# A change to a kernel

A Trainium2 kernel in raw Bass. Each change is traced through the code before it is run; then its result is given, and at the end why.

## The inputs

From the reference program:

~~~python
kernel_name = 'mk_dlrm_tower_d1_rec_r8_b3a1e7'
~~~

The reference program's inputs, by name, type and shape:

~~~text
dense_ctx: float32 [512, 16]
ids: int32 [512, 26]
tbl_0: float32 [12500, 32]
tbl_1: float32 [1250, 32]
tbl_2: float32 [1250, 32]
tbl_3: float32 [1000, 32]
tbl_4: float32 [12500, 32]
tbl_5: float32 [1000, 32]
tbl_6: float32 [1250, 32]
tbl_7: float32 [1250, 32]
tbl_8: float32 [1000, 32]
tbl_9: float32 [12500, 32]
tbl_10: float32 [1000, 32]
tbl_11: float32 [12500, 32]
tbl_12: float32 [125000, 32]
tbl_13: float32 [1000, 32]
tbl_14: float32 [12500, 32]
tbl_15: float32 [125000, 32]
tbl_16: float32 [12500, 32]
tbl_17: float32 [1000, 32]
tbl_18: float32 [1000, 32]
tbl_19: float32 [125000, 32]
tbl_20: float32 [125000, 32]
tbl_21: float32 [12500, 32]
tbl_22: float32 [1000, 32]
tbl_23: float32 [125000, 32]
tbl_24: float32 [125000, 32]
tbl_25: float32 [12500, 32]
W_top1: float32 [272, 512]
b_top1: float32 [512]
W_top2: float32 [512, 256]
b_top2: float32 [256]
W_top3: float32 [256, 1]
L0_rec_W1: float32 [128, 26, 26]
L0_rec_b1: float32 [128]
L0_rec_W2: float32 [128, 128, 26]
L0_rec_b2: float32 [128]
~~~

## The kernel

This version passes the check below.

~~~python
from contextlib import ExitStack
import concourse.bass as bass
from concourse import mybir
from concourse.alu_op_type import AluOpType as ALU
F32 = mybir.dt.float32
BF16 = mybir.dt.bfloat16
I32 = mybir.dt.int32
ACT = mybir.ActivationFunctionType
AX = mybir.AxisListType
P = 128
NF = 26
NH = NF // 2
K = 32
B = 512
G = B // P
NT = P // 4
PARTS = ((0, NH), (NH, NF - 2), (NF - 2, NF))
Q1 = (NH + 1) // 2
Q2 = NH - Q1
NIN = NH + Q1 * (Q1 - 1) // 2 + Q2 * (Q2 - 1) // 2
SGL = NIN
ONE = SGL + NH
HALF = 64
ACR = HALF
NX = Q1 * Q2
MC = ACR + NX
assert ONE + 2 == HALF
BLK = 4
NB = NT // BLK
XBLK = 8
TB = NB + NT // XBLK
LW = 2 * (HALF + NX)
L3_AT = 1
OH_AT = (4, 6)
WARM_CTX, WARM_VA = 9, 7
RING = 3
MIX = NX + NH * NH
PR = NIN + NX + NIN + 1
PR_ACROSS, PR_OWN, PR_ONE = NIN, NIN + NX, PR - 1
GR = NH * NF + NH * NH
GCH = (127, 128, 126, 126)
GC = len(GCH)
GOFF = tuple(sum(GCH[:i]) for i in range(GC))
assert sum(GCH) == GR and GOFF[2] <= NH * NF and GCH[2] == GCH[3]
H = 128
CTX = 16
SLOTS = P // CTX
CTX_SLOTS = ("hi", "mid", "lo", None, "hi", "mid", "hi", None)
D1, D2 = 512, 256
OH = (3, 5, 8, 10)
OH_G = 1
OCT = 8
OR = 1000 // OCT
M1, M2 = D1 // P, D2 // P
def inner_pairs():
    at, out = NH, []
    for q_first, q_end in ((0, Q1), (Q1, NH)):
        for p in range(q_first, q_end - 1):
            n = q_end - 1 - p
            out.append((at, p, p + 1, n))
            at += n
    assert at == NIN
    return out
def build(nc, a, y):
    with ExitStack() as ctx:
        def sb(name, shape, dt=F32):
            return ctx.enter_context(nc.sbuf_tensor(name, shape, dt))
        def sem(name):
            return ctx.enter_context(nc.semaphore(name))
        idx = sb("idx", [P, G, NF], I32)
        emb = sb("emb", [P, G, NF * K])
        l = sb("l", [P, NT, LW])
        R = sb("r", [P, NT, 4, NF])
        t_in = sb("t_in", [P, NF, P])
        t_ac = sb("t_ac", [P, NH, P])
        gram = sb("gram", [P, GC, P])
        ident = sb("ident", [P, P])
        w1 = sb("w1", [P, NF, NF])
        w2_room = sb("w2_room", [P, NF * PR])
        prod = w2_room[:, :].rearrange("p (j w) -> p j w", w=PR)
        w2t = sb("w2t", [P, NF, H])
        w1s = sb("w1s", [P, 2 * PR + MIX + NX])
        w1p = [w1s[:, 0:PR], w1s[:, PR + MIX + NX:]]
        w1x = [w1s[:, PR:PR + NX], w1s[:, PR + MIX:PR + MIX + NX]]
        w1ab = w1s[:, PR + NX:PR + MIX].rearrange("p (u v) -> p u v", v=NH)
        w1_of = [w1s[:, 0:PR + MIX], w1s[:, PR + NX:]]
        w1g = sb("w1g", [P, GR])
        mix = sb("mix", [P, NF, MIX])
        vh_in = sb("vh_in", [P, NF, P])
        vh_ac = sb("vh_ac", [P, NH, MC])
        v_in = sb("v_in", [P, NF, H])
        v_ac = sb("v_ac", [P, NH, H])
        wg = sb("wg", [P, GC, H])
        rows = sb("rows", [10, P])
        cols = sb("cols", [P, 10])
        kb = sb("kb", [P, 2])
        ctx_in = sb("ctx_in", [P, G, CTX])
        ctx_part = sb("ctx_part", [P, G, CTX], BF16)
        ctx_rest = [sb(f"ctx_rest{i}", [P, G, CTX]) for i in range(2)]
        ctx_x = sb("ctx_x", [P, G, SLOTS, CTX])
        ctx_t = sb("ctx_t", [P, G, P], BF16)
        wt1 = sb("wt1", [P, 2, D1])
        wt1c_in = sb("wt1c_in", [P, D1])
        wt1c_mid = sb("wt1c_mid", [P, D1], BF16)
        wt1c_rest = [sb("wt1c_rest", [P, D1]), wt1c_in]
        wt1c = sb("wt1c", [P, D1], BF16)
        wt2 = sb("wt2", [P, M1, D2])
        z = sb("z", [P, 2, P])
        h1 = sb("h1", [P, M1, P])
        h2 = sb("h2", [P, M2, P])
        yrow = sb("yrow", [1, B])
        octet = sb("octet", [P, len(OH), B - OH_G * P], I32)
        onehot = octet[:, :, :].bitcast(F32)
        small_tbl = sb("small_tbl", [P, len(OH), OCT * K])
        place_in = sb("place_in", [P, G - OH_G, len(OH)], I32)
        place = sb("place", [P, G - OH_G, len(OH)])
        mask = sb("mask", [P, G - OH_G, len(OH), OCT])
        iota_p = sb("iota_p", [P, 1], I32)
        iota_pf = sb("iota_pf", [P, 1])
        iota_a = sb("iota_a", [P, OCT], I32)
        iota_af = sb("iota_af", [P, OCT])
        masked = ctx_x[:, :, :, :].rearrange("p g s c -> p (g s c)").rearrange("p (f a d) -> p f a d", f=2, a=OCT)
        gram_dram = nc.dram_tensor("gram_scratch", [GR, P], F32, kind="Internal").ap()
        ring = [ctx.enter_context(nc.psum_tensor(f"ring{i}", [P, 512], F32)) for i in range(RING)]
        sg = [ctx.enter_context(nc.psum_tensor(f"sg_{x}", [P, 512], F32)) for x in "ab"]
        sgt = [bank[:, 0:NT * NH].rearrange("p (t f) -> p t f", f=NH) for bank in sg]
        zp = [None, ctx.enter_context(nc.psum_tensor("z2p", [P, 512], F32))[:, 0:P]]
        h1p = ctx.enter_context(nc.psum_tensor("h1p", [P, M1, P], F32))
        h2y = ctx.enter_context(nc.psum_tensor("h2y", [P, 4, P], F32))
        h2p, yp = [h2y[:, m, :] for m in range(M2)], h2y[0:1, M2, :]
        h2_tail, y_tail = [h1p[:, 0, :], h2p[1]], zp[1][0:1, :]
        ids_in = sem("ids_in")
        w2_in = sem("w2_in")
        w1_in = sem("w1_in")
        rows_in = sem("rows_in")
        ctx_loaded = sem("ctx_loaded")
        wt_in = sem("wt_in")
        wt1c_loaded = sem("wt1c_loaded")
        gathered = [[sem(f"gathered{g}_{c}") for c in range(3)] for g in range(G)]
        part_in = sem("part_in")
        ident_step = sem("ident_step")
        ctx_split = sem("ctx_split")
        wt1c_split = sem("wt1c_split")
        pre_done = sem("pre_done")
        pre_out = sem("pre_out")
        w1_ready = sem("w1_ready")
        vh_mixed = sem("vh_mixed")
        vh_ready = sem("vh_ready")
        zeroed = sem("zeroed")
        gap_zeroed = sem("gap_zeroed")
        singles = sem("singles")
        singles_out = sem("singles_out")
        r_ready = sem("r_ready")
        pairs = sem("pairs")
        t_done = sem("t_done")
        t_out = sem("t_out")
        gram_a_stored = sem("gram_a_stored")
        gram_b_stored = sem("gram_b_stored")
        gram_in = sem("gram_in")
        z2_done = sem("z2_done")
        z1_done = sem("z1_done")
        z1_ready = sem("z1_ready")
        z2_ready = sem("z2_ready")
        h1_done = sem("h1_done")
        h1_ready = sem("h1_ready")
        h2_done = sem("h2_done")
        h2_ready = sem("h2_ready")
        y_done = sem("y_done")
        y_ready = sem("y_ready")
        y_out = sem("y_out")
        octet_in = sem("octet_in")
        place_loaded = sem("place_loaded")
        small_in = sem("small_in")
        iota_ready = sem("iota_ready")
        octet_step = sem("octet_step")
        onehot_ready = sem("onehot_ready")
        picked = sem("picked")
        masked_ready = sem("masked_ready")
        picked_out = sem("picked_out")
        kb_ready = sem("kb_ready")
        def cut(count, most):
            return [(j, min(most, count - j)) for j in range(0, count, most)]
        pre = [("ctx", 0, 0), ("small", 0, 0)]
        pre += [("mix", x, 1) for x in range(NF)]
        pre += [("wg", 0, 0)]
        EARLY = len(pre)
        pre += [("v_ac", j, n) for j, n in cut(NH, 4)]
        LATE = len(pre)
        pre += [("v_in", j, n) for j, n in cut(NH, 4)]
        LATER = len(pre)
        pre += [("v_in", NH + j, n) for j, n in cut(NH, 4)]
        at = {b: n for n, b in enumerate(pre)}
        turns = [("pre", n) for n in range(EARLY)] + [("t", n) for n in range(TB)]
        def picks(g):
            return [("oh", (g - OH_G) * 2 + k) for k in range(2)] if OH_G <= g < G else []
        turns += [("pre", n) for n in range(EARLY, LATE)] + picks(1)
        turns += [("pre", n) for n in range(LATE, len(pre))] + [("z1", 0)]
        for g in range(1, G):
            for n in range(TB):
                turns += [("t", TB * g + n)]
                if n in OH_AT and picks(g + 1):
                    turns += [picks(g + 1)[OH_AT.index(n)]]
            turns += [("z1", g)]
        turn_of = {t: i for i, t in enumerate(turns)}
        def bank_of(kind, n):
            return ring[turn_of[kind, n] % RING]
        def bank_free(kind, n):
            i = turn_of[kind, n] - RING
            if i < 0:
                return None
            old, m = turns[i]
            return {"pre": pre_out, "t": t_out, "z1": z1_ready, "oh": picked_out}[old], m + 1
        h1_tail = [bank[:, 0:P] for bank in ring if bank is not bank_of("z1", G - 1)] + [bank[:, 0:P] for bank in sg]
        MIX_OUT = [at[("mix", NH - 1, 1)] + 1, at[("mix", NF - 1, 1)] + 1]
        def rows_of(g, f0, f1):
            return sum(not (g >= OH_G and f in OH) for f in range(f0, f1))
        def lc(c, col, n):
            o = c * HALF + col if col < HALF else 2 * HALF + c * NX + col - HALF
            return l[:, :, o:o + n]
        def vcol(c, js, col, n):
            if col < HALF:
                return vh_in[:, js, c * HALF + col:c * HALF + col + n]
            return vh_ac[:, js, c * HALF + col - HALF:c * HALF + col - HALF + n]
        block = ctx.enter_context(nc.Block())
        @block.sync
        def _(sp):
            sp.dma_start(idx[:, :, :], a["ids"].rearrange("(g p) f -> p g f", p=P)).then_inc(ids_in, 16)
            sp.dma_start(w2t[:, :, :], a["L0_rec_W2"]).then_inc(w2_in, 16)
            sp.dma_start(w1[:, :, :], a["L0_rec_W1"]).then_inc(w1_in, 16)
            sp.dma_start(wt1[:, :, :], a["W_top1"][0:2 * P, :].rearrange("(c p) n -> p c n", p=P)).then_inc(wt_in, 16)
            for s in range(SLOTS):
                sp.dma_start(wt1c_in[s * CTX:(s + 1) * CTX, :], a["W_top1"][2 * P:2 * P + CTX, :]).then_inc(wt1c_loaded, 16)
            sp.dma_start(wt2[:, :, :], a["W_top2"].rearrange("(c p) n -> p c n", p=P)).then_inc(wt_in, 16)
            sp.dma_start(octet[0:OR, :, :], a["octet_ids"]).then_inc(octet_in, 16)
            sp.dma_start(place_in[:, :, :], a["place_ids"]).then_inc(place_loaded, 16)
            for i, f in enumerate(OH):
                sp.dma_start(small_tbl[0:OR, i, :], a[f"tbl_{f}"].rearrange("(r a) d -> r (a d)", a=OCT)).then_inc(small_in, 16)
            for g in range(G):
                for c, (f0, f1) in enumerate(PARTS):
                    sp.wait_ge(gathered[g][c], 16 * rows_of(g, f0, f1))
                    sp.sem_inc(part_in, 1)
            sp.wait_ge(y_ready, G)
            sp.dma_start(y.rearrange("b o -> o b"), yrow[:, :]).then_inc(y_out, 16)
            sp.wait_ge(y_out, 16)
        @block.gpsimd
        def _(pool):
            pool.memset(ident[:, :], 0.0).then_inc(ident_step, 1)
            pool.wait_ge(ident_step, 1)
            pool.affine_select(out=ident[:, :], in_=ident[:, :], compare_op=ALU.not_equal, fill=1.0, base=0,
                               pattern=[[-1, P]], channel_multiplier=1).then_inc(ident_step, 1)
            pool.iota(iota_p[:, :], pattern=[[0, 1]], base=0, channel_multiplier=1).then_inc(iota_ready, 1)
            pool.iota(iota_a[:, :], pattern=[[1, OCT]], base=0, channel_multiplier=0).then_inc(iota_ready, 1)
            pool.wait_ge(ids_in, 16)
            for g in range(G):
                for f in range(NF):
                    if g >= OH_G and f in OH:
                        continue
                    part = [c for c, (f0, f1) in enumerate(PARTS) if f0 <= f < f1][0]
                    pool.indirect_dma_start(
                        out=emb[:, g, f * K:(f + 1) * K], out_offset=None, in_=a[f"tbl_{f}"][:, :],
                        in_offset=bass.IndirectOffsetOnAxis(ap=idx[:, g, f:f + 1], axis=0),
                    ).then_inc(gathered[g][part], 16)
        @block.vector
        def _(dve):
            dve.memset(ctx_x[:, :, :, :], 0.0).then_inc(ctx_split, 1)
            for c in range(2):
                dve.memset(lc(c, ONE, 1), 1.0)
                dve.memset(lc(c, ONE + 1, 1), 0.0)
                dve.memset(vh_in[:, c * NH:(c + 1) * NH, c * HALF:(c + 1) * HALF], 0.0)
                dve.memset(vh_in[:, (1 - c) * NH:(2 - c) * NH, c * HALF + SGL:(c + 1) * HALF], 0.0)
            dve.memset(vh_ac[:, :, NX:HALF], 0.0)
            dve.memset(t_ac[P // 4:HALF, :, :], 0.0).then_inc(gap_zeroed, 1)
            dve.wait_ge(ctx_loaded, 16)
            x = ctx_in
            for n, part in enumerate(("hi", "mid", "lo")):
                dve.tensor_copy(ctx_part[:, :, :], x[:, :, :]).then_inc(ctx_split, 1)
                dve.wait_ge(ctx_split, 2 * n + 2)
                for s in range(SLOTS):
                    if CTX_SLOTS[s] == part:
                        last = dve.tensor_copy(ctx_x[:, :, s, :], ctx_part[:, :, :])
                if n < 2:
                    last = dve.tensor_tensor(ctx_rest[n][:, :, :], x[:, :, :], ctx_part[:, :, :], ALU.subtract)
                    x = ctx_rest[n]
                last.then_inc(ctx_split, 1)
                dve.wait_ge(ctx_split, 2 * n + 3)
            dve.memset(R[:, 0:NT // 2, :, :], 0.0)
            dve.wait_ge(w1_in, 16)
            dve.tensor_tensor(w1ab, w1[:, 0:NH, NH:NF], w1[:, NH:NF, 0:NH].rearrange("p v u -> p u v"), ALU.add)
            for c in range(2):
                o = c * NH
                last = dve.tensor_tensor(w1x[c].rearrange("p (u v) -> p u v", v=Q2), w1[:, o:o + Q1, o + Q1:o + NH],
                                         w1[:, o + Q1:o + NH, o:o + Q1].rearrange("p v u -> p u v"), ALU.add)
            last.then_inc(w1_ready, 1)
            dve.wait_ge(w1_ready, 1)
            w1flat = w1[:, :, :].rearrange("p u v -> p (u v)")
            for c in range(2):
                o = c * NH
                d0 = o * (NF + 1)
                pairs_of = w1p[1 - c]
                dve.tensor_copy(pairs_of[:, 0:NH], w1flat[:, d0:d0 + (NH - 1) * (NF + 1) + 1:NF + 1])
                for col, p, q, n in inner_pairs():
                    dve.tensor_tensor(pairs_of[:, col:col + n], w1[:, o + p, o + q:o + q + n],
                                      w1[:, o + q:o + q + n, o + p], ALU.add)
                last = dve.tensor_copy(pairs_of[:, PR_ACROSS:PR_OWN], w1x[c])
            last.then_inc(w1_ready, 1)
            dve.wait_ge(w1_ready, 2)
            for d in range(2):
                last = dve.tensor_copy(w1p[d][:, PR_OWN:PR_ONE], w1p[1 - d][:, 0:NIN])
            last.then_inc(w1_ready, 1)
            wga = w1g[:, 0:NH * NF].rearrange("p (u v) -> p u v", v=NF)
            dve.tensor_copy(wga[:, :, 0:NH], w1[:, 0:NH, 0:NH])
            dve.tensor_copy(wga[:, :, NH:NF], w1ab)
            dve.tensor_copy(w1g[:, NH * NF:GR].rearrange("p (u v) -> p u v", v=NH), w1[:, NH:NF, NH:NF]).then_inc(w1_ready, 1)
            def mixed(c, x0, x1, quarters):
                first, n = (0, NH * NH) if not quarters else (NH * NH, NX)
                if c == 0:
                    first = NX - first if not quarters else 0
                v = mix[:, c * NH + x0:c * NH + x1, first:first + n]
                return v.rearrange("p x (u v) -> p x u v", v=NH if not quarters else Q2)
            def mixed_terms(c):
                dve.wait_ge(pre_out, MIX_OUT[c])
                def m(x, xn, u, un):
                    v = mixed(c, x, x + xn, False)
                    return v[:, :, u:u + un, :] if c == 0 else v[:, :, :, u:u + un].rearrange("p x j u -> p x u j")
                def sums(dst, x, xn, u, un):
                    return dve.tensor_tensor(dst, m(x, xn, u, un), m(u, un, x, xn).rearrange("p q x j -> p x q j"), ALU.add)
                js = slice((1 - c) * NH, (2 - c) * NH)
                for p in range(NH):
                    dve.tensor_copy(vcol(c, js, p, 1).rearrange("p j o -> p (j o)"), m(p, 1, p, 1).rearrange("p a b j -> p (a b j)"))
                for col, p, q, n in inner_pairs():
                    sums(vcol(c, js, col, n).rearrange("p j (x q) -> p x q j", x=1), p, 1, q, n)
                for p in range(Q1):
                    last = sums(vcol(c, slice(0, NH), ACR + p * Q2, Q2).rearrange("p j (x q) -> p x q j", x=1), p, 1, Q1, Q2)
                last.then_inc(vh_mixed, 1)
            def add_unmixed(c):
                dve.wait_ge(pre_out, MIX_OUT[1])
                dve.wait_ge(vh_mixed, c + 1)
                js, w = slice((1 - c) * NH, (2 - c) * NH), prod[:, (1 - c) * NH:(2 - c) * NH, :]
                v, x = vcol(c, js, 0, NIN), vcol(c, slice(0, NH), ACR, NX)
                if c == 0:
                    dve.tensor_copy(vcol(c, js, ONE, 1), w[:, :, PR_ONE:PR])
                dve.tensor_tensor(v, v, w[:, :, 0:NIN], ALU.add)
                dve.tensor_tensor(x, x, w[:, :, PR_ACROSS:PR_OWN], ALU.add).then_inc(vh_ready, 1)
            def own_terms(c):
                for quarter, (x0, x1) in enumerate(((0, Q1), (Q1, NH))):
                    js = slice(c * NH + Q1, c * NH + NH) if quarter == 0 else slice(c * NH, c * NH + Q1)
                    def m(x, xn, u, un):
                        v = mixed(c, x, x + xn, True)
                        u -= x0
                        return v[:, :, u:u + un, :] if quarter == 0 else v[:, :, :, u:u + un].rearrange("p x j u -> p x u j")
                    for p in range(x0, x1):
                        dve.tensor_copy(vcol(c, js, p, 1).rearrange("p j o -> p (j o)"), m(p, 1, p, 1).rearrange("p a b j -> p (a b j)"))
                    for col, p, q, n in inner_pairs():
                        if x0 <= p < x1:
                            last = dve.tensor_tensor(
                                vcol(c, js, col, n).rearrange("p j (x q) -> p x q j", x=1),
                                m(p, 1, q, n), m(q, n, p, 1).rearrange("p q x j -> p x q j"), ALU.add)
                last.then_inc(vh_mixed, 1)
                dve.wait_ge(vh_mixed, 3 + c)
                js, w = slice(c * NH, (c + 1) * NH), prod[:, c * NH:(c + 1) * NH, :]
                v = vcol(c, js, 0, NIN)
                if c == 0:
                    dve.tensor_copy(vcol(c, js, ONE, 1), w[:, :, PR_ONE:PR])
                dve.tensor_tensor(v, v, w[:, :, PR_OWN:PR_ONE], ALU.add).then_inc(vh_ready, 1)
            def one_hot():
                dve.wait_ge(iota_ready, 2)
                dve.wait_ge(octet_in, 16)
                dve.tensor_copy(iota_pf[:, :], iota_p[:, :])
                dve.tensor_copy(iota_af[:, :], iota_a[:, :])
                dve.tensor_scalar(octet[0:OR, :, :], octet[0:OR, :, :], 3, None, ALU.logical_shift_right).then_inc(octet_step, 1)
                dve.wait_ge(place_loaded, 16)
                dve.tensor_scalar(place_in[:, :, :], place_in[:, :, :], OCT - 1, None, ALU.bitwise_and).then_inc(octet_step, 1)
                dve.wait_ge(octet_step, 2)
                dve.tensor_scalar(onehot[0:OR, :, :], octet[0:OR, :, :], iota_pf[0:OR, 0:1], None, ALU.is_equal).then_inc(onehot_ready, 1)
                dve.tensor_copy(place[:, :, :], place_in[:, :, :]).then_inc(octet_step, 1)
                dve.wait_ge(octet_step, 3)
                n = (G - OH_G) * len(OH)
                dve.tensor_tensor(mask[:, :, :, :].rearrange("p g f a -> p (g f) a"),
                                  place[:, :, :].rearrange("p g f -> p (g f)").unsqueeze(2).to_broadcast([P, n, OCT]),
                                  iota_af[:, :].unsqueeze(1).to_broadcast([P, n, OCT]), ALU.is_equal).then_inc(octet_step, 1)
                dve.wait_ge(octet_step, 4)
            def pick(g):
                for kind, n in picks(g):
                    k = n % 2
                    dve.wait_ge(picked, n + 1)
                    src = bank_of("oh", n)[:, :].rearrange("p (f a d) -> p f a d", f=2, a=OCT)
                    pair = mask[:, g - OH_G, 2 * k:2 * k + 2, :].unsqueeze(3).to_broadcast([P, 2, OCT, K])
                    if n > 0:
                        dve.wait_ge(picked_out, n)
                    dve.tensor_tensor(masked, src, pair, ALU.mult).then_inc(masked_ready, 1)
                    dve.wait_ge(masked_ready, n + 1)
                    f0, f1 = OH[2 * k], OH[2 * k + 1]
                    dst = emb[:, g, :].rearrange("p (f d) -> p f d", d=K)[:, f0:f1 + 1:f1 - f0, :]
                    dve.tensor_reduce(dst, masked.rearrange("p f a d -> p f d a"), AX.X, ALU.add).then_inc(picked_out, 1)
            def take_part(g, part):
                f0, f1 = PARTS[part]
                c = f0 // NH
                o = f0 - c * NH
                w = f1 - f0
                dve.wait_ge(part_in, 3 * g + part + 1)
                if part == 0 and picks(g):
                    dve.wait_ge(picked_out, picks(g)[-1][1] + 1)
                dve.transpose(sgt[c][:, :, o:o + w].rearrange("p t f -> p f t"),
                              emb[:, g, f0 * K:f1 * K]).then_inc(singles, 1)
                if g > 0 and part < 2:
                    dve.wait_ge(t_done, TB * g)
                dve.wait_ge(singles, 3 * g + part + 1)
                dve.tensor_copy(lc(c, SGL + o, w), sgt[c][:, :, o:o + w]).then_inc(singles_out, 1)
                if g > 0 and part == 0:
                    dve.wait_ge(t_done, TB * g)
                for q in range(4):
                    s = slice(K * q, K * (q + 1))
                    last = dve.tensor_copy(R[s, :, q, f0:f1], sgt[c][s, :, o:o + w])
                last.then_inc(r_ready, 1)
            def squares(c):
                return dve.tensor_tensor(lc(c, 0, NH), sgt[c], lc(c, SGL, NH), ALU.mult)
            def products(c, runs):
                for col, p, q, n in runs:
                    last = dve.tensor_tensor(lc(c, col, n), sgt[c][:, :, q:q + n],
                                             lc(c, SGL + p, 1).to_broadcast([P, NT, n]), ALU.mult)
                return last
            inner = inner_pairs()
            across = [(ACR + p * Q2, p, Q1, Q2) for p in range(Q1)]
            def build_a(g):
                take_part(g, 0)
                dve.wait_ge(singles_out, 3 * g + 1)
                squares(0)
                products(0, inner + across).then_inc(pairs, 2)
            def build_b(g):
                take_part(g, 1)
                take_part(g, 2)
                dve.wait_ge(singles_out, 3 * g + 3)
                squares(1)
                products(1, inner).then_inc(pairs, 1)
                products(1, across).then_inc(pairs, 1)
            def split_wt1c():
                mid, lo = slice(P // 2, 3 * P // 4), slice(3 * P // 4, P)
                low = slice(P // 2, P)
                dve.wait_ge(wt1c_loaded, 16 * SLOTS)
                dve.tensor_copy(wt1c[:, :], wt1c_in[:, :]).then_inc(wt1c_split, 1)
                dve.wait_ge(wt1c_split, 1)
                dve.tensor_tensor(wt1c_rest[0][low, :], wt1c_in[low, :], wt1c[low, :], ALU.subtract).then_inc(wt1c_split, 1)
                dve.wait_ge(wt1c_split, 2)
                dve.tensor_copy(wt1c[mid, :], wt1c_rest[0][mid, :])
                dve.tensor_copy(wt1c_mid[lo, :], wt1c_rest[0][lo, :]).then_inc(wt1c_split, 1)
                dve.wait_ge(wt1c_split, 3)
                dve.tensor_tensor(wt1c_rest[1][lo, :], wt1c_rest[0][lo, :], wt1c_mid[lo, :], ALU.subtract).then_inc(wt1c_split, 1)
                dve.wait_ge(wt1c_split, 4)
                dve.tensor_copy(wt1c[lo, :], wt1c_rest[1][lo, :]).then_inc(wt1c_split, 1)
            dve.memset(R[:, NT // 2:NT, :, :], 0.0).then_inc(zeroed, 1)
            split_wt1c()
            dve.wait_ge(zeroed, 1)
            one_hot()
            build_a(0)
            mixed_terms(0)
            add_unmixed(0)
            build_b(0)
            mixed_terms(1)
            add_unmixed(1)
            own_terms(0)
            own_terms(1)
            pick(1)
            for g in range(1, G):
                build_a(g)
                build_b(g)
                pick(g + 1)
        @block.tensor
        def _(pe):
            def keep_warm(count):
                for _ in range(count):
                    pe.matmul(h1p[:, 0, :], ident[:, :], ident[:, :], start=True, stop=True)
            def prepare(n):
                kind, c, m = pre[n]
                ps = bank_of("pre", n)
                if bank_free("pre", n):
                    pe.wait_ge(*bank_free("pre", n))
                if kind == "small":
                    pe.wait_ge(rows_in, 16 * 5)
                    last = pe.transpose(ps[:, 0:10], rows[:, :], ident[0:10, 0:10])
                elif kind == "ctx":
                    keep_warm(WARM_CTX)
                    pe.wait_ge(ctx_split, 7)
                    for g in range(G):
                        last = pe.transpose(ps[:, g * P:(g + 1) * P], ctx_x[:, g, :, :].rearrange("p s c -> p (s c)"), ident[:, :])
                elif kind == "mix":
                    if c == 0:
                        pe.wait_ge(w1_ready, 3)
                        pe.wait_ge(pre_out, at[("small", 0, 0)] + 1)
                        pe.wait_ge(w2_in, 16)
                    last = pe.matmul(ps[:, 0:PR + MIX], w2t[:, c, :], w1_of[c // NH], start=True, stop=True)
                elif kind == "wg":
                    pe.wait_ge(w1_ready, 4)
                    for i in range(GC):
                        w = GCH[i]
                        last = pe.transpose(ps[0:w, i * H:(i + 1) * H], w1g[:, GOFF[i]:GOFF[i] + w], ident[:, :])
                else:
                    if kind == "v_ac":
                        pe.wait_ge(vh_ready, 2)
                    else:
                        pe.wait_ge(vh_ready, 3 if c < NH else 4)
                    v = {"v_ac": vh_ac, "v_in": vh_in}[kind]
                    for i in range(m):
                        last = pe.transpose(ps[0:v.shape[2], i * H:(i + 1) * H], v[:, c + i, :], ident[:, :])
                last.then_inc(pre_done, 1)
            def t_block(g, n, first):
                if n == 0:
                    pe.wait_ge(pairs, 4 * g + 3)
                    pe.wait_ge(r_ready, 3 * (g + 1))
                elif n == NB:
                    pe.wait_ge(pairs, 4 * (g + 1))
                pe.wait_ge(*bank_free("t", TB * g + n))
                ps = bank_of("t", TB * g + n)
                if n < NB:
                    for i in range(BLK):
                        t = n * BLK + i
                        last = pe.matmul(ps[:, i * 4 * NF:(i + 1) * 4 * NF], l[:, t, 0:P],
                                         R[:, t, :, :].rearrange("p q f -> p (q f)"), start=True, stop=True)
                else:
                    for i in range(XBLK):
                        t = (n - NB) * XBLK + i
                        s = slice(i * 4 * NH, (i + 1) * 4 * NH)
                        pe.matmul(ps[0:NX, s], l[:, t, P:P + NX], R[:, t, :, NH:NF], start=True, stop=True)
                        last = pe.matmul(ps[HALF:HALF + NX, s], l[:, t, P + NX:LW], R[:, t, :, 0:NH], start=True, stop=True)
                last.then_inc(t_done, 1)
            def look_up(g, ks=(0, 1)):
                for kind, n in [p for p in picks(g) if p[1] % 2 in ks]:
                    if n == 0:
                        pe.wait_ge(onehot_ready, 1)
                        pe.wait_ge(small_in, 16 * len(OH))
                    pe.wait_ge(*bank_free("oh", n))
                    ps = bank_of("oh", n)
                    for i in range(2):
                        f = 2 * (n % 2) + i
                        last = pe.matmul(ps[:, i * OCT * K:(i + 1) * OCT * K], onehot[0:OR, f, (g - OH_G) * P:(g - OH_G + 1) * P],
                                         small_tbl[0:OR, f, :], start=True, stop=True)
                    last.then_inc(picked, 1)
            def gram_part(g):
                pe.wait_ge(gram_in, 48 * (g + 1))
                pe.wait_ge(*bank_free("z1", g))
                for i in range(GC):
                    w = GCH[i]
                    last = pe.matmul(bank_of("z1", g)[:, 0:P], wg[0:w, i, :], gram[0:w, i, :], start=(i == 0), stop=(i == GC - 1))
                last.then_inc(z1_done, 1)
            def z_group(g, first, tail=False):
                def inner(j0, j1, start=False, stop=False):
                    for j in range(j0, j1):
                        last = pe.matmul(zp[1], v_in[:, j, :], t_in[:, j, :], start=(start and j == j0), stop=(stop and j == j1 - 1))
                    return last
                def across(start=False, stop=False):
                    for j in range(NH):
                        last = pe.matmul(zp[1], v_ac[0:MC, j, :], t_ac[0:MC, j, :], start=(start and j == 0), stop=(stop and j == NH - 1))
                    return last
                if first:
                    pe.wait_ge(t_out, TB * (g + 1))
                    pe.wait_ge(pre_out, LATE)
                    across(start=True)
                    for n in range(LATE, LATER):
                        prepare(n)
                    pe.wait_ge(pre_out, LATER)
                    inner(0, NH)
                    for n in range(LATER, len(pre)):
                        prepare(n)
                    gram_part(g)
                    pe.wait_ge(pre_out, len(pre))
                    inner(NH, NF, stop=True).then_inc(z2_done, 1)
                    return
                pe.wait_ge(t_out, TB * g + NB)
                inner(0, NF, start=True)
                pe.wait_ge(t_out, TB * (g + 1))
                if not tail:
                    across(stop=True).then_inc(z2_done, 1)
                    gram_part(g)
                    return
                across(stop=True).then_inc(z2_done, 1)
                gram_part(g)
                pe.wait_ge(z2_ready, g + 1)
                for m in range(M1):
                    pe.matmul(h1_tail[m], wt1c[:, m * P:(m + 1) * P], ctx_t[:, g, :], start=True, stop=False)
                    pe.matmul(h1_tail[m], wt1[:, 1, m * P:(m + 1) * P], z[:, 1, :], start=False, stop=False)
                pe.wait_ge(z1_ready, g + 1)
                for m in range(M1):
                    pe.matmul(h1_tail[m], wt1[:, 0, m * P:(m + 1) * P], z[:, 0, :],
                              start=False, stop=True).then_inc(h1_done, 1)
            def layer1(g):
                pe.wait_ge(z1_ready, g + 1)
                pe.wait_ge(z2_ready, g + 1)
                for m in range(M1):
                    s = slice(m * P, (m + 1) * P)
                    pe.matmul(h1p[:, m, :], wt1c[:, s], ctx_t[:, g, :], start=True, stop=False)
                    pe.matmul(h1p[:, m, :], wt1[:, 0, s], z[:, 0, :], start=False, stop=False)
                    last = pe.matmul(h1p[:, m, :], wt1[:, 1, s], z[:, 1, :], start=False, stop=True)
                last.then_inc(h1_done, 1)
            def layer2(g, out, tail=False):
                for m in range(M2):
                    for kc in range(M1):
                        if m == 0:
                            pe.wait_ge(h1_ready, M1 * g + kc + 1)
                        last = pe.matmul(out[m], wt2[:, kc, m * P:(m + 1) * P], h1[:, kc, :],
                                         start=(kc == 0), stop=(kc == M1 - 1))
                    if tail or m == M2 - 1:
                        last.then_inc(h2_done, 1)
            def layer3(g, out, tail=False):
                if not tail:
                    pe.wait_ge(h2_ready, M2 * (g + 1))
                for kc in range(M2):
                    if tail:
                        pe.wait_ge(h2_ready, M2 * g + kc + 1)
                    last = pe.matmul(out, cols[:, 6 + kc:7 + kc], h2[:, kc, :], start=(kc == 0), stop=(kc == M2 - 1))
                last.then_inc(y_done, 1)
            pe.wait_ge(ident_step, 2)
            for n in range(EARLY):
                prepare(n)
            for n in range(TB):
                t_block(0, n, True)
            for n in range(EARLY, LATE):
                prepare(n)
            look_up(1)
            z_group(0, True)
            pe.wait_ge(wt_in, 32)
            pe.wait_ge(wt1c_split, 5)
            for g in range(1, G - 1):
                layer1(g - 1)
                layer2(g - 1, h2p)
                for n in range(TB):
                    t_block(g, n, False)
                    if n == L3_AT:
                        layer3(g - 1, yp)
                    if n in OH_AT:
                        look_up(g + 1, (OH_AT.index(n),))
                z_group(g, False)
            layer1(G - 2)
            layer2(G - 2, h2p)
            for n in range(TB):
                t_block(G - 1, n, False)
                if n == L3_AT:
                    layer3(G - 2, yp)
            z_group(G - 1, False, tail=True)
            pe.wait_ge(y_ready, G - 1)
            layer2(G - 1, h2_tail, tail=True)
            layer3(G - 1, y_tail, tail=True)
        @block.scalar
        def _(act):
            act.dma_start(ctx_in[:, :, :], a["dense_ctx"].rearrange("(g p) c -> p g c", p=P)).then_inc(ctx_loaded, 16)
            act.dma_start(rows[0:4, :], a["b_top1"].rearrange("(r n) -> r n", n=P)).then_inc(rows_in, 16)
            act.dma_start(rows[4:6, :], a["b_top2"].rearrange("(r n) -> r n", n=P)).then_inc(rows_in, 16)
            act.dma_start(rows[6:8, :], a["W_top3"].rearrange("(r n) o -> r (n o)", n=P)).then_inc(rows_in, 16)
            act.dma_start(rows[8:9, :], a["L0_rec_b1"].rearrange("(r n) -> r n", n=P)).then_inc(rows_in, 16)
            act.dma_start(rows[9:10, :], a["L0_rec_b2"].rearrange("(r n) -> r n", n=P)).then_inc(rows_in, 16)
            def take_out(n):
                kind, c, m = pre[n]
                ps = bank_of("pre", n)
                act.wait_ge(pre_done, n + 1)
                if kind == "small":
                    for d in range(2):
                        act.copy(w1p[d][:, PR_ONE:PR], ps[:, 8:9])
                    last = act.copy(cols[:, :], ps[:, 0:10])
                elif kind == "ctx":
                    for g in range(G):
                        last = act.copy(ctx_t[:, g, :].rearrange("p (t q) -> p t q", q=4),
                                        ps[:, g * P:(g + 1) * P].rearrange("p (q t) -> p t q", q=4))
                elif kind == "mix":
                    unmixed, mixed = (0, PR) if c < NH else (MIX, 0)
                    act.copy(prod[:, c, :], ps[:, unmixed:unmixed + PR])
                    last = act.copy(mix[:, c, :], ps[:, mixed:mixed + MIX])
                elif kind == "wg":
                    for i in range(GC):
                        last = act.copy(wg[0:GCH[i], i, :], ps[0:GCH[i], i * H:(i + 1) * H])
                else:
                    r, dst = (MC, v_ac) if kind == "v_ac" else (P, v_in)
                    dst = dst[0:r, c:c + m, :]
                    last = act.copy(dst.rearrange("p j h -> p (j h)"), ps[0:r, 0:m * H])
                last.then_inc(pre_out, 1)
            for n in range(EARLY):
                take_out(n)
            act.mul(kb[:, :], cols[:, 8:10], float(K)).then_inc(kb_ready, 1)
            act.wait_ge(kb_ready, 1)
            def copy_block(g, n):
                act.wait_ge(t_done, TB * g + n + 1)
                ps = bank_of("t", TB * g + n)
                if n < NB:
                    act.copy(t_in[:, :, n * 4 * BLK:(n + 1) * 4 * BLK],
                             ps[:, 0:BLK * 4 * NF].rearrange("p (x j) -> p j x", j=NF)).then_inc(t_out, 1)
                else:
                    if g == 0 and n == NB:
                        act.wait_ge(gap_zeroed, 1)
                    src = ps[:, 0:XBLK * 4 * NH].rearrange("p (x j) -> p j x", j=NH)
                    s = slice((n - NB) * 4 * XBLK, (n - NB + 1) * 4 * XBLK)
                    act.copy(t_ac[0:NX, :, s], src[0:NX, :, :])
                    act.copy(t_ac[HALF:HALF + NX, :, s], src[HALF:HALF + NX, :, :]).then_inc(t_out, 1)
            def gram_out(g):
                act.wait_ge(t_out, TB * g + NB)
                act.dma_start(gram_dram[0:NH * NF, :].rearrange("(u v) b -> u v b", v=NF),
                              t_in[SGL:SGL + NH, :, :]).then_inc(gram_a_stored, 16)
                act.dma_start(gram_dram[NH * NF:GR, :].rearrange("(u v) b -> u v b", v=NH),
                              t_in[HALF + SGL:HALF + SGL + NH, NH:NF, :]).then_inc(gram_b_stored, 16)
            def gram_turn(g):
                act.wait_ge(gram_a_stored, 16 * (g + 1))
                for i in range(2):
                    act.dma_start(gram[0:GCH[i], i, :], gram_dram[GOFF[i]:GOFF[i] + GCH[i], :]).then_inc(gram_in, 16)
                act.wait_ge(gram_b_stored, 16 * (g + 1))
                act.dma_start(gram[0:GCH[2], 2:GC, :],
                              gram_dram[GOFF[2]:GR, :].rearrange("(c p) b -> p c b", c=2)).then_inc(gram_in, 16)
            def z_copy(g, order):
                done, ready = (z1_done, z2_done), (z1_ready, z2_ready)
                for i in order:
                    act.wait_ge(done[i], g + 1)
                    src = zp[1] if i else bank_of("z1", g)[:, 0:P]
                    act.activation(z[:, i, :], src, ACT.Identity, bias=kb[:, i:i + 1]).then_inc(ready[i], 1)
            def relu1(g):
                act.wait_ge(h1_done, g + 1)
                for m in range(M1):
                    act.activation(h1[:, m, :], h1p[:, m, :], ACT.Relu, bias=cols[:, m:m + 1]).then_inc(h1_ready, 1)
            def relu2(g):
                act.wait_ge(h2_done, g + 1)
                for m in range(M2):
                    act.activation(h2[:, m, :], h2p[m], ACT.Relu, bias=cols[:, 4 + m:5 + m]).then_inc(h2_ready, 1)
            def y_copy(g, src):
                act.wait_ge(y_done, g + 1)
                yg = yrow[:, g * P:(g + 1) * P]
                act.copy(yg.rearrange("o (q t) -> o t q", q=4), src.rearrange("o (t q) -> o t q", q=4)).then_inc(y_ready, 1)
            for n in range(TB):
                copy_block(0, n)
                if n == NB:
                    gram_out(0)
            for n in range(EARLY, LATE):
                take_out(n)
            gram_turn(0)
            for n in range(LATE, len(pre)):
                take_out(n)
            z_copy(0, (0, 1))
            def group(g):
                relu1(g - 1)
                relu2(g - 1)
                for n in range(TB):
                    copy_block(g, n)
                    if n == NB:
                        gram_out(g)
                    if n == L3_AT:
                        y_copy(g - 1, yp)
                gram_turn(g)
            for g in range(1, G - 1):
                group(g)
                z_copy(g, (1, 0))
            group(G - 1)
            z_copy(G - 1, (1, 0))
            for m in range(M1):
                act.wait_ge(h1_done, G - 1 + m + 1)
                act.activation(h1[:, m, :], h1_tail[m], ACT.Relu, bias=cols[:, m:m + 1]).then_inc(h1_ready, 1)
            for m in range(M2):
                act.wait_ge(h2_done, G - 1 + m + 1)
                act.activation(h2[:, m, :], h2_tail[m], ACT.Relu, bias=cols[:, 4 + m:5 + m]).then_inc(h2_ready, 1)
            y_copy(G - 1, y_tail)
_INS = (["dense_ctx", "ids"] + [f"tbl_{f}" for f in range(NF)]
        + ["W_top1", "b_top1", "W_top2", "b_top2", "W_top3", "L0_rec_W1", "L0_rec_b1", "L0_rec_W2", "L0_rec_b2", "octet_ids", "place_ids"])
def kernel(**inputs):
    import numpy as _np
    import concourse.bacc as _bacc
    from concourse import mybir as _mybir
    from concourse.bass_utils import run_bass_kernel_spmd as _run
    inputs = dict(inputs)
    by_field = _np.transpose(_np.asarray(inputs["ids"])[OH_G * P:, list(OH)])
    inputs["octet_ids"] = _np.broadcast_to(by_field, (OR,) + by_field.shape)
    inputs["place_ids"] = _np.transpose(by_field.reshape(len(OH), G - OH_G, P), (2, 1, 0))
    nc = _bacc.Bacc("TRN2", target_bir_lowering=False, num_devices=1)
    arrays, args = {}, {}
    for name in _INS:
        x = inputs[name] if name != "L0_rec_W2" else _np.transpose(_np.asarray(inputs[name]), (1, 2, 0))
        x = _np.ascontiguousarray(x)
        arrays[f"in_{name}"] = x
        args[name] = nc.dram_tensor(f"in_{name}", x.shape, _mybir.dt.from_np(x.dtype), kind="ExternalInput").ap()
    y = nc.dram_tensor("out_y", (B, 1), _mybir.dt.float32, kind="ExternalOutput").ap()
    build(nc, args, y)
    r = _run(nc, [arrays], core_ids=[0])
    return r.results[0]["out_y"]
~~~

## The check

Each version is built for the chip and then run in the instruction-level simulator with its race detector on. The run must end, and the outputs must be finite and agree with the reference within bounds. A version can fail by a data race, a semaphore race, a deadlock, NaN or inf, wrong values, a read of memory that it has not written, or a refusal by the build. The simulator fills memory that was never written with NaN and refuses most reads of bytes that still belong to an earlier tile. The race detector takes semaphore waits and drains, with what follows from them, as order. Queue order serves between TensorE's matmuls and transposes, except in the row-tile case below; on another engine it does not order a compute instruction's write after an earlier compute instruction's read, whatever the distance. It also counts as data races, when nothing orders them, two engines on one PSUM bank and 32-partition quadrant, reads included; two matmuls from different row tiles of one tiling mode into one bank and quadrant; and two Pool instructions in which different Q7 cores both read or both write the same 16 partitions, the cores being counted from each operand's start partition. A wait on an engine's compute instruction covers its earlier compute instructions. Most reads of SBUF or PSUM bytes last written under another tensor's name are refused, padding included.

## Change 1, to the kernel above

~~~diff
--- before.py
+++ after.py
@@ -400,6 +400,8 @@
                 dve.wait_ge(part_in, 3 * g + part + 1)
                 if part == 0 and picks(g):
                     dve.wait_ge(picked_out, picks(g)[-1][1] + 1)
+                if g == 1 and part == 0:
+                    dve.wait_ge(r_ready, 3)
                 dve.transpose(sgt[c][:, :, o:o + w].rearrange("p t f -> p f t"),
                               emb[:, g, f0 * K:f1 * K]).then_inc(singles, 1)
                 if g > 0 and part < 2:
@@ -408,6 +410,8 @@
                 dve.tensor_copy(lc(c, SGL + o, w), sgt[c][:, :, o:o + w]).then_inc(singles_out, 1)
                 if g > 0 and part == 0:
                     dve.wait_ge(t_done, TB * g)
+                if g == 0:
+                    return
                 for q in range(4):
                     s = slice(K * q, K * (q + 1))
                     last = dve.tensor_copy(R[s, :, q, f0:f1], sgt[c][s, :, o:o + w])
@@ -449,7 +453,6 @@
                 dve.tensor_copy(wt1c[lo, :], wt1c_rest[1][lo, :]).then_inc(wt1c_split, 1)
             dve.memset(R[:, NT // 2:NT, :, :], 0.0).then_inc(zeroed, 1)
             split_wt1c()
-            dve.wait_ge(zeroed, 1)
             one_hot()
             build_a(0)
             mixed_terms(0)
@@ -513,8 +516,10 @@
                 if n < NB:
                     for i in range(BLK):
                         t = n * BLK + i
-                        last = pe.matmul(ps[:, i * 4 * NF:(i + 1) * 4 * NF], l[:, t, 0:P],
-                                         R[:, t, :, :].rearrange("p q f -> p (q f)"), start=True, stop=True)
+                        fields = R[:, t, :, :].rearrange("p q f -> p (q f)")
+                        s = slice(i * 4 * NF, (i + 1) * 4 * NF)
+                        pe.matmul(ps[0:HALF, s], l[:, t, 0:HALF], fields, start=True, stop=True)
+                        last = pe.matmul(ps[HALF:P, s], l[:, t, HALF:P], fields, start=True, stop=True)
                 else:
                     for i in range(XBLK):
                         t = (n - NB) * XBLK + i
@@ -670,9 +675,21 @@
                     dst = dst[0:r, c:c + m, :]
                     last = act.copy(dst.rearrange("p j h -> p (j h)"), ps[0:r, 0:m * H])
                 last.then_inc(pre_out, 1)
+            def fill_r(part):
+                f0, f1 = PARTS[part]
+                c = f0 // NH
+                o, w = f0 - c * NH, f1 - f0
+                act.wait_ge(zeroed, 1)
+                act.wait_ge(singles, part + 1)
+                for q in range(4):
+                    s = slice(K * q, K * (q + 1))
+                    last = act.copy(R[s, :, q, f0:f1], sgt[c][s, :, o:o + w])
+                last.then_inc(r_ready, 1)
             for n in range(EARLY):
                 take_out(n)
             act.mul(kb[:, :], cols[:, 8:10], float(K)).then_inc(kb_ready, 1)
+            for part in range(len(PARTS)):
+                fill_r(part)
             act.wait_ge(kb_ready, 1)
             def copy_block(g, n):
                 act.wait_ge(t_done, TB * g + n + 1)
~~~

### Trace

1. The diff, hunk by hunk.
 - `take_part` gains `dve.wait_ge(r_ready, 3)` for g == 1, part 0, before the transpose into `sgt[0]`.
 - `take_part` returns early for g == 0, so DVE no longer makes the four R copies or the `r_ready` increments of group 0.
 - `dve.wait_ge(zeroed, 1)` before `one_hot()` is removed.
 - `t_block`, n < NB: one 128-column matmul becomes two of 64 columns, into `ps[0:HALF, s]` and `ps[HALF:P, s]`.
 - ACT gains `fill_r(part)`, which waits on `zeroed` and `singles`, copies `sgt[c]` (PSUM banks sg_a, sg_b) into R and increments `r_ready`. It is called for parts 0, 1, 2 between the `kb` mul and the wait on `kb_ready`.

2. The wait on `r_ready` 3. Who raises it? `fill_r(0)`, `fill_r(1)` and `fill_r(2)` each add 1 from ACT, which gives 3. DVE adds 1 per part for g = 1, 2, 3, reaching 6, 9 and 12. PE waits `3 * (g + 1)`, that is 3, 6, 9, 12, so the counts agree. Can increments from the two engines mix below a wait? DVE's first increment (part 0, g == 1) comes after its wait for 3, and ACT adds nothing afterwards. No value is ambiguous. The same wait puts the g = 1 transposes, all later on the DVE queue, after ACT's group 0 reads of sg_a and sg_b.

3. The early return. Group 0 calls `take_part(0, 0)` in `build_a(0)`, then parts 1 and 2 in `build_b(0)`. Each still transposes (`singles` +1) and still copies `lc(c, SGL + o, w)` (`singles_out` +1). `squares` and `products` wait on `singles_out` 1 and then 3, which are still reached. `last` is not used after the return, so no name is missing. For g ≥ 1 the path is as before, apart from the new wait.

4. The removed wait on `zeroed`. Which accesses leaned on it? None by itself: it stood ahead of DVE's group 0 writes into R, and DVE's waits on `wt1c_split` already covered its two memsets of R. Those writes are now ACT's, and `fill_r` has `act.wait_ge(zeroed, 1)`. The increment sits on the second memset, and a wait on an engine's compute instruction covers its earlier compute instructions, so the first half is included. DVE's g = 1 R writes follow its wait on `r_ready` 3, which itself follows `zeroed`. R is zeroed before it is filled on every path.

5. The split matmul. `l[:, t, 0:64]` and `l[:, t, 64:128]` are stationary operands on 128 rows and 64 columns. Outputs begin at PSUM partitions 0 and 64, so the column tiles are 0 and 64 and the row tile is the same, starting at 0. Do they disturb one another's bits? Each has `start=True`, whose zero region is its own quadrants, 0-1 or 2-3, and nothing accumulates. Four blocks of 104 columns fill 416 of 512. Each output element has the same contraction as before. `last` is the second matmul of the last block, and TensorE matmuls complete in program order, so `t_done` covers both halves. The values are unchanged.

6. Deadlock around `fill_r`. ACT reaches it after EARLY take_outs, which need `w1_ready` 3 and 4, raised by DVE before `build_a(0)`. `fill_r(1)` and `fill_r(2)` need `singles` 2 and 3. DVE reaches those after `mixed_terms(0)` and `add_unmixed(0)`, which wait on `pre_out` up to `MIX_OUT[1]` = 28; ACT has already raised that in EARLY. PE's `t_block(0, 0)` waits on `r_ready` 3 and `pairs` 3. There is no cycle. `own_terms` on DVE needs `vh_mixed`, raised by DVE itself.

7. The new ACT operands. `act.copy(R[s, :, q, f0:f1], sgt[c][s, :, o:o + w])` reads fp32 PSUM on a 32-partition slice and writes SBUF on the same partitions; ScalarE may do both. The bytes read were written by DVE's transpose under the same bank, covered by `singles` ≥ part + 1.

8. Question: while ACT reads sg_a, what does DVE do in that bank? Group 0, part 0, on DVE:
 - transpose writes `sgt[0][:, :, 0:13]`, `singles` = 1;
 - `dve.wait_ge(singles, 1)`;
 - `dve.tensor_copy(lc(0, SGL, 13), sgt[0][:, :, 0:13])`, a read of sg_a on all 128 partitions;
 - wait `singles_out` 1, then `squares(0)` and `products(0, inner + across)`, which read `sgt[0]` again.
 ACT, `fill_r(0)`: wait `zeroed` 1, wait `singles` 1, then for q = 0..3 read `sgt[0]` on partitions 0-31, 32-63, 64-95, 96-127.
 ACT's waits cover DVE only up to the transpose. They leave out the `lc` copy, squares and products, none of which ACT waits on (`singles_out` and `pairs` are absent from `fill_r`). In the other direction, DVE between the transpose and `products` waits only on its own `singles` and `singles_out`. So each of the four ACT reads meets DVE reads of the same bank in the same quadrant with nothing between them.

9. Could something earlier order them by chance? ACT's previous waits are `pre_done` up to EARLY. PE raises those after `w1_ready` 3 and 4, `ctx_split` and the like, all DVE increments before `build_a(0)`. `kb` is ACT-only. DVE's next wait on ACT is `pre_out` at `MIX_OUT[0]` in `mixed_terms(0)`, which comes after `products(0)` and names take_outs that precede `fill_r`. No chain closes the gap. The PSUM page of the Trainium skill says a ScalarE read together with a VectorE read in one bank and quadrant raises PSUM_COLLISION, and the check counts reads too.

10. Bank sg_b. `fill_r(1)` waits `singles` 2. After that, DVE copies `lc(1, SGL, 11)` from `sgt[1]`, then for part 2 transposes into `sgt[1][:, :, 11:13]`, a write into the same bank while ACT may be reading columns 0:11. The columns are disjoint, but bank and quadrant are the same and there is no order. `squares(1)` and `products(1, ...)` meet `fill_r(2)` in the same way.

11. Weighing. Semaphore counts, R's zeroing, the split matmul and operand legality all hold, and the values would be right if the banks never collided. The group 0 reads of sg_a by ACT and DVE are unordered on every schedule, and sg_b repeats it with a DVE write. The first fault to be met is `fill_r(0)` against DVE's `lc` copy or `squares(0)`/`products(0)`, a PSUM bank conflict. The forecast is a data race.

Verdict before the run: it fails with a data race (chance of passing: 4 in 100).

### Result

The version failed with a data race.

~~~text
PsumBankConflict: PSUM bank conflict (core 0): Activation READ(sg_a) and the earlier DVE READ(sg_a) both use PSUM bank 3, partitions 0-31, and nothing orders them: the earlier instruction is DVE instruction #92 and engine Activation is only synchronized with DVE instructions through #72.
Prior Instruction I-501 : DVE TensorTensor out=[dt.float32@l_set+164:[[6784, 128], [212, 32], [1, 6]]] in=[dt.float32@sg_a_set+7:[[512, 128], [13, 32], [1, 6]], dt.float32@l_set+55:[[6784, 128], [212, 32], [0, 6]]] op=AluOpType.mult  update:S[pairs]+=2
Current Instruction I-2037 : ACT TensorCopy wait:S[singles]>=1 out=[dt.float32@r_set:[[3328, 32], [104, 32], [1, 13]]] in=[dt.float32@sg_a_set:[[512, 32], [1, 416]]] 
~~~

## Trying a fix

Step 8 found it: I-2037 is `fill_r(0)` reading `sg_a` after `singles` 1; I-501, DVE #92, is the last across product (p=6), carrying `pairs` += 2, beyond the covered #72. Step 10 names `sg_b`. Fills need `pairs` 2 and 4.

~~~diff
--- before.py
+++ after.py
@@ -681,5 +681,5 @@
                 o, w = f0 - c * NH, f1 - f0
                 act.wait_ge(zeroed, 1)
-                act.wait_ge(singles, part + 1)
+                act.wait_ge(pairs, 2 if part == 0 else 4)
                 for q in range(4):
                     s = slice(K * q, K * (q + 1))
~~~

`pairs` 2 follows every group 0 DVE access to `sg_a`, and `pairs` 4 follows those to `sg_b`, including the part 2 transpose. DVE returns to either bank only after `r_ready` 3. No cycle arises: DVE reaches `pairs` 4 using `pre_out` values raised in EARLY, before ACT's fills. Later increments of `pairs` follow the counted ones on DVE. The remaining risk is a fault hidden behind this one, perhaps in the split matmul. Chance of passing: 93 in 100.

The patched version passed the check.

The patched version passes, so the run confirms that waiting for `pairs` 2 and 4 removes the reported conflict, and none remained on sg_b; it was not run on a chip. This cures the fault and keeps the R copies on ACT. It gives up any overlap of those fills with DVE's products on the same bank. Another place to mend is the source: `lc(c, SGL + o, w)` holds the same values in SBUF. No run tested a hunk alone.

## Why change 1 failed

The rule that decides the case comes from the check and from the PSUM page of the Trainium skill: two engines may not touch one bank and quadrant at once, reads included. In the passing kernel DVE made the R copies itself, so one engine did all the reading of the sg banks in group 0. The page measured ScalarE and VectorE reads colliding with status 1004 and wrong data, so a chip run in which they overlap would end with that error and could return wrong values; this kernel was not run on a chip.

The trace in hindsight. Steps 8 and 9 decided it and hold: one found the unordered reads, the other closed the remaining routes of order. Recounts hold: `MIX_OUT[1]` is 28, four blocks fill 416 columns, and part 1 is 11 wide. Step 10's second conflict, on sg_b, is in no message; the patched version orders it as well, since parts 1 and 2 wait for `pairs` 4. The passing run is also consistent with steps 2 to 6, whose edits the patched version keeps: the wait on `r_ready` 3, the early return, the removed wait, the split matmuls and the place of `fill_r` on ACT's queue.

To carry over. When a PSUM read moves to another engine, order it against every remaining access of the old engine to that bank and quadrant, reads included; a wait on the write that filled the bank is not enough.
